# A change to a kernel

A Trainium2 kernel in Tile. Each change is traced through the code before it is run; then its result is given, and at the end why.

## The inputs

From the reference program:

~~~python
kernel_name = 'mk_xattn_ffn_d1_seqx_r2_e051e2'
~~~

The reference program's inputs, by name, type and shape:

~~~text
x: float32 [8, 224, 1024]
ctx_2048: float32 [8, 750, 1024]
itok_BxS_0_1023: int32 [8, 224]
L0_xattn_W_kvc: float32 [1024, 256]
L0_xattn_W_dq: float32 [1024, 384]
L0_xattn_W_uq: float32 [384, 2048]
L0_xattn_W_qr: float32 [384, 1024]
L0_xattn_W_uk: float32 [256, 2048]
L0_xattn_W_kr: float32 [256, 64]
L0_xattn_W_uv: float32 [256, 2048]
L0_xattn_W_o: float32 [2048, 1024]
L0_ffn_weight: float32 [1024, 1024]
L0_ffn_bias: float32 [1024]
~~~

## The kernel

This version passes the check below. Parts that the changes do not touch are left out, as marked.

~~~python
from contextlib import ExitStack
import numpy as np
import concourse.bass as bass
import concourse.tile as tile
from concourse import mybir
from concourse.masks import make_identity
from concourse._compat import with_exitstack
FP = mybir.dt.float32
FR = mybir.dt.float32r
I32 = mybir.dt.int32
U32 = mybir.dt.uint32
AF = mybir.ActivationFunctionType
ALU = mybir.AluOpType
AX = mybir.AxisListType
PSUM = bass.MemoryType.PSUM
B, LQ, LK, D = 8, 224, 750, 1024
H, HD, KVC, QC, R = 16, 128, 256, 384, 64
NTOK = B * LQ
# ... lines 19 to 25 stand in the diff
HQ = GQ // 2
NS = 128
GB = LQ // GQ
SG = 8
NST = NTOK // (GQ * SG)
TROWS = LK + 2 * 8 + 1
MEANROW = LK + 2 * LOOK
SMAX = LK - 1 + LOOK
BLK = 2 * LQ
# ... lines 35 to 44 stand in the diff
NB = NTOK // BLK
NEG = -1e30
LATER = mybir.DependencyInfo(mybir.DependencyClass.NoSync, mybir.DependencyReason.DATA)
EPS = 1e-5
SCALE = float(np.float32(1.0) / np.sqrt(HD + R).astype(np.float32))
@with_exitstack
def tile_window_mla_binary_ffn(
# ... lines 52 to 57 stand in the diff
    w_kvc: bass.AP,
    w_kr: bass.AP,
    w_dq: bass.AP,
    w_uq: bass.AP,
    w_qr: bass.AP,
    w_ukT: bass.AP,
    w_uv: bass.AP,
    w_o: bass.AP,
    w_f: bass.AP,
# ... lines 67 to 73 stand in the diff
):
    nc = tc.nc
    def cast(ap):
        return ap.bitcast(FP)
    def split(hi, lo, src, eng=nc.vector, after=None):
        a = nc.scalar.activation(hi, src, AF.Copy)
        with tc.issue_after(after) if after else ExitStack():
            b = eng.tensor_tensor(lo, src, cast(hi), ALU.subtract)
        return a.ins, b.ins
    def mm3(ps, ah, al, bh, bl, start, stop):
        nc.tensor.matmul(out=ps, lhsT=ah, rhs=bh, start=start, stop=False)
        nc.tensor.matmul(out=ps, lhsT=ah, rhs=bl, start=False, stop=False)
        nc.tensor.matmul(out=ps, lhsT=al, rhs=bh, start=False, stop=stop)
# ... lines 87 to 94 stand in the diff
    qn_d = [dram.tile([H, 128, 2, n * SG * GQ], FP, name=f"qn{s}") for s, n in blocks]
    qr_d = [dram.tile([H * 32, 2, BLK], FP, name=f"qr{n}") for n in range(NB)]
# ... lines 97 to 109 stand in the diff
    epst = const.tile([128, 1], FP, name="epst")
    nc.vector.memset(epst, EPS)
    rest = ctx.enter_context(ExitStack())
    wap = pool(rest, "wa", side="right")
    stgp = pool(rest, "stg", bufs=5, side="right")
    def weights():
        return wap.tile([128, 2, 4096], FR, name="wa", tag="wa")
    def stage():
        return stgp.tile([128, 1024], FR, name="stg", tag="stg")
    def load_weights(dst, src, n, lo=nc.vector):
        for c in range(0, n, 1024):
            raw = cast(stage())
            nc.sync.dma_start(out=raw, in_=src[:, bass.ds(c, 1024)])
            split(dst[0][:, bass.ds(c, 1024)], dst[1][:, bass.ds(c, 1024)], raw, lo)
            yield
    def pieces(t0, m):
        for i, (s, n) in enumerate(blocks):
            lo, hi = max(t0, s * SG * GQ), min(t0 + m, (s + n) * SG * GQ)
            if lo < hi:
                yield i, lo, hi
    def load_qn(i, h):
        n = blocks[i][1] * SG * GQ
# ... lines 132 to 152 stand in the diff
    with ExitStack() as p01:
        xq = pool(p01, "xq")
        uqp = pool(p01, "uqp")
        tpp = pool(p01, "tpp", bufs=2, space=PSUM)
        dqt = weights()
        dq = [dqt[:, i, 0 : NCK * QC] for i in range(2)]
        uq = [uqp.tile([128, 3 * H * HD], FR, name=f"uq{i}") for i in range(2)]
# ... lines 160 to 175 stand in the diff
            ks = pool(p0, "ks", bufs=2)
            kps = pool(p0, "kps", bufs=3, space=PSUM)
            fps = pool(p0, "fps", bufs=3, space=PSUM)
            wk = [kc.tile([128, NCK, KVC + R], FR, name=f"wk{i}") for i in range(2)]
            warm = fps.tile([128, 128], FP, name="warm", tag="f")
            for _ in range(8):
                nc.tensor.matmul(out=warm, lhsT=ones, rhs=ones, start=True, stop=True)
            wkr = kc.tile([128, 2, 96], FP, name="wkr")
            nc.sync.dma_start(out=wkr[:, :, 0:R], in_=w_kr)
            nc.sync.dma_start(out=wkr[:, :, R:], in_=w_kr[:, :, 0 : 96 - R])
            wraw = [cast(stage()) for _ in range(2)]
            for k in range(0, NCK, 2):
                nc.sync.dma_start(out=wraw[k // 4][:, bass.ds(k % 4 * KVC, 2 * KVC)], in_=w_kvc[:, bass.ds(k * KVC, 2 * KVC)])
# ... lines 189 to 195 stand in the diff
                for c in range(4):
                    nc.tensor.transpose(tp[:, c, :], part[:, bass.ts(c, 128)], ident)
                nc.vector.tensor_copy(wTs[i], tp)
            for k, part, wT in zip(range(0, NCK, 2), parts, wTs):
                k2 = slice(k, k + 2)
                split(wk[0][:, k2, 0:KVC], wk[1][:, k2, 0:KVC], part.rearrange("p (k c) -> p k c", c=KVC), nc.gpsimd)
                fold = fps.tile([128, 2, 96], FP, name="fold", tag="f")
                for j in range(2):
                    for c in range(2):
                        nc.tensor.matmul(
                            out=fold[:, j, :], lhsT=wT[:, 2 * j + c, :], rhs=wkr[:, c, :], start=c == 0, stop=c == 1
                        )
                split(wk[0][:, k2, KVC:], wk[1][:, k2, KVC:], fold[:, :, 0:R])
# ... lines 209 to 219 stand in the diff
                yield from load_weights(uq, w_uq, 3 * H * HD)
                segs = kc.tile([NS, NTOK // GQ], I32, name="segs")
                nc.sync.dma_start(out=segs, in_=seg_slot)
                segf = kc.tile([NS, NTOK // GQ], FP, name="segf")
                nc.vector.tensor_scalar(segf, segs, 0.0, float(SMAX), ALU.max, ALU.min)
                nc.vector.tensor_scalar(idx, segf, cslot[:, 0:1], cslot[:, 1:2], ALU.mult, ALU.add)
                yield
                nc.vector.tensor_scalar(segf, segf, cslot[:, 1:2], None, ALU.add)
                low = kc.tile([NS, NTOK // GQ], FP, name="low")
                nc.vector.tensor_scalar(low, segf, float(LOOK), NEG / SCALE, ALU.is_lt, ALU.mult)
                nc.vector.tensor_scalar(segf, segf, float(SMAX), NEG / SCALE, ALU.is_gt, ALU.mult)
                nc.vector.tensor_tensor(negs, low, segf, ALU.add)
                yield
                dd = cslot[:, 3 : 3 + GQ].unsqueeze(1).to_broadcast([NS, LQ // GQ, GQ])
                for b in range(B):
                    sa = kc.tile([NS, LQ], I32, name="sa", bufs=2)
                    nc.sync.dma_start(out=sa, in_=seg_all[:, bass.ts(b, LQ)].to_broadcast([NS, LQ]))
                    tm, m = kc.tile([NS, LQ], FP, name="tm"), kc.tile([NS, LQ], FP, name="m", bufs=2)
                    nc.vector.tensor_scalar(tm, sa, 0.0, None, ALU.is_lt)
                    nc.vector.tensor_scalar(m, sa, float(SMAX), None, ALU.is_gt)
                    nc.vector.tensor_tensor(tm, tm, m, ALU.add)
                    m3 = m.rearrange("p (g q) -> p g q", q=GQ)
                    nc.vector.tensor_scalar(m3, dd, -1.0, cslot[:, 2:3], ALU.mult, ALU.add)
                    nc.vector.tensor_tensor(m, m, tm, ALU.mult)
                    nc.vector.tensor_tensor(m3, m3, dd, ALU.add)
                    nc.sync.dma_start(out=mexp_d[:, bass.ts(b, LQ)], in_=m)
                    yield
            def mean_row(b, kvs):
# ... lines 248 to 263 stand in the diff
                for t in range(NKT):
                    raw = cast(stage())[:, : NCK * KT]
# ... lines 266 to 287 stand in the diff
                nc.gpsimd.tensor_tensor(t1, kr, ropek[:, 0], ALU.mult)
                nc.gpsimd.tensor_tensor(t2[:, :, 0:32], kr[:, :, 32:64], ropek[:, 1, :, 0:32], ALU.mult)
# ... lines 290 to 297 stand in the diff
                pass
            for _ in first:
                pass
        with ExitStack() as p1:
            qw = pool(p1, "qw")
            qs = pool(p1, "qs", bufs=2)
            qps = pool(p1, "qps", bufs=6, space=PSUM)
            qrw = [qw.tile([128, 3 * H * R], FR, name=f"qrw{i}") for i in range(2)]
            ropeq = qw.tile([128, 2, LQ], FP, name="ropeq")
            nc.sync.dma_start(out=ropeq, in_=c_ropeq)
            qr_job = load_weights(qrw, w_qr, 3 * H * R)
            def project(w, width, m, qc):
                ps = qps.tile([128, BLK], FP, name="ps")
                for k in range(3):
                    c = bass.ds(k * width + m * 128, 128)
                    mm3(ps, w[0][:, c], w[1][:, c], qc[0][:, k, :], qc[1][:, k, :], k == 0, k == 2)
                return ps
            def project_rope(n, h4, qc):
                pa = project(qrw, H * R, 2 * h4, qc)
                pb = project(qrw, H * R, 2 * h4 + 1, qc)
                cs, sn = (ropeq[:, i, :].unsqueeze(1).to_broadcast([128, 2, LQ]) for i in range(2))
                ts = [qs.tile([128, 2, LQ], FP, name=f"t{i}", bufs=1) for i in range(4)]
                for t, (p, r) in zip(ts, ((pa, cs), (pb, sn), (pa, sn), (pb, cs))):
                    nc.vector.tensor_tensor(t, p.rearrange("p (b t) -> p b t", b=2), r, ALU.mult)
                st = qs.tile([128, 2, 2, LQ], FP, name="qst")
                nc.gpsimd.tensor_tensor(st[:, 0], ts[0], ts[1], ALU.subtract)
                nc.gpsimd.tensor_tensor(st[:, 1], ts[2], ts[3], ALU.add)
                nc.sync.dma_start(out=qr_d[n][bass.ts(h4, 128)], in_=st.rearrange("p a b t -> p a (b t)"))
            def compress(n, xnT):
                qc = [qw.tile([128, 3, BLK], FR, name=f"qc{i}", bufs=2) for i in range(2)]
                for m in range(3):
                    ps = qps.tile([128, BLK], FP, name="ps")
                    for k in range(NCK):
                        c = bass.ds(k * QC + m * 128, 128)
                        mm3(ps, dq[0][:, c], dq[1][:, c], xnT[0][:, k, :], xnT[1][:, k, :], k == 0, k == NCK - 1)
                    split(qc[0][:, m, :], qc[1][:, m, :], ps)
                    if n == 0:
                        next(mean, None)
                        next(qr_job, None)
                return qc
            qc = compress(0, xnT)
            for n in range(NB):
                if n + 1 < NB:
# ... lines 341 to 347 stand in the diff
                        if n + 2 == NB:
                            ukt = weights()
                            uk = [ukt[:, i, :] for i in range(2)]
                            uk_job = load_weights(uk, w_ukT, H * KVC)
                            kept = []
                            for i in (1, 0):
                                t = xp.tile([128, NCK, BLK], FR, name=f"xnT{i}", tag=f"xnT{i}")
                                t = t.rearrange("p k (i t) -> p k i t", i=2)
                                kept += [t[:, k] for k in range(NCK)]
                    if n == NB - 1 and m < 4:
                        next(uk_job)
                    ps = project(uq, H * HD, m, qc)
                    st = stage()[:, 0 : 2 * BLK].rearrange("p (i t) -> p i t", i=2)
                    w = BLK if n + 1 < NB else LQ
                    split(st[:, 0, :w], st[:, 1, :w], ps[:, :w])
                    if w < BLK:
                        split(kept[m][:, 0, :], kept[m][:, 1, :], ps[:, w:])
                    for i, lo, hi in pieces(n * BLK, w):
                        o = blocks[i][0] * SG * GQ
                        nc.sync.dma_start(
                            out=qn_d[i][m][:, :, lo - o : hi - o], in_=cast(st[:, :, lo - n * BLK : hi - n * BLK])
# ... lines 369 to 374 left out
    pv = ExitStack()
    asm = pool(pv, "asm", bufs=2)
    vpe = pool(pv, "vpe", bufs=2)
    vwin = pool(pv, "vwin", bufs=VWIN)
    pvp = ExitStack()
# ... lines 380 to 405 stand in the diff
            qas[i] = qap.tile([128, 2, H, QB], FP, name="qa")
            for h in range(H):
                qn = kept[h] if i == turns[0] else load_qn(i, h)
                for c in range(2):
                    ps = aps.tile([128, 512], FP, name="b", tag="b")[:, :nt]
                    cols = bass.ds(h * KVC + c * 128, 128)
# ... lines 412 to 428 stand in the diff
            nc.vector.tensor_tensor(
                comp, comp, negs[:, bass.ts(st, SG)].unsqueeze(2).to_broadcast([NS, SG, H]), ALU.add
            )
            cp = apt.tile([128, 128], FP, name="cp", tag="sm")
            nc.tensor.transpose(cp, comp.rearrange("p a h -> p (a h)"), ident)
            yield
            full = [128, 2, HQ, WIN]
            mx = asm.tile(full[:3], FP, name="mx", bufs=1)
            nc.vector.tensor_reduce(mx, slots(cp), AX.X, ALU.max)
            tsc = asm.tile(full, FP, name="tsc", bufs=1)
            nc.vector.tensor_tensor(tsc, slots(cp), mx.unsqueeze(3).to_broadcast(full), ALU.subtract)
            ex = asm.tile(full, FP, name="ex", bufs=1)
            nc.scalar.activation(ex, tsc, AF.Exp, scale=SCALE)
            yield
            sm = asm.tile(full[:3], FP, name="sm", bufs=1)
            nc.vector.tensor_reduce(sm, ex, AX.X, ALU.add)
            nc.vector.reciprocal(sm, sm)
            nc.vector.tensor_tensor(slots(pr), ex, sm.unsqueeze(3).to_broadcast(full), ALU.mult)
            yield
            pp = apt.tile([128, 128], FP, name="pp", tag="sm")
            nc.tensor.transpose(pp, pr, ident)
            pts = asm.tile([NS, 128], FP, name="pts", bufs=1)
            nc.scalar.activation(pts, pp, AF.Copy)
# ... lines 452 to 467 stand in the diff
        wts, qas, gathers = {}, {}, {}
        pending = iter(())
        turns = [len(blocks) - 1] + list(range(len(blocks) - 1))
        groups = [gg for i in turns for gg in range(blocks[i][0] * SG, sum(blocks[i]) * SG)]
        place = {gg: p for p, gg in enumerate(groups)}
        for h, _ in enumerate(absorb(turns[0])):
            if h == H // 2:
                load_qr(groups[0] // GB)
        for i, follow in zip(turns, turns[1:] + [None]):
            s0, ns = blocks[i]
            tok0 = s0 * SG * GQ
            qa = qas.pop(i)
            nxt = iter(()) if follow is None else absorb(follow)
            if follow is None:
                uvt = weights()
                uv = [uvt[:, e, :] for e in range(2)]
                uv_job = load_weights(uv, w_uv, 2 * H * HD)
            done = 1
            next(nxt, None)
            for st in range(s0, s0 + ns):
                comp = asm.tile([NS, SG, H], FP, name="comp")
# ... lines 489 to 510 stand in the diff
                pending = softmax(st, comp)
            for _ in nxt:
                pass
    p2r.close()
    pair = ExitStack()
    final = blocks[-1][0] * SG
    outer = ctx.enter_context(ExitStack())
    vps = pool(pvp, "vps", bufs=7, space=PSUM)
    pet = xp.tile([NS, SHARES, H, GQ], FP, name="xnT1", tag="xnT1")
    pts, mxs = {}, {}
    def prepare(gg, after):
        st, g = gg // SG, gg % SG
        if st not in pts:
            pts[st] = vpe.tile([NS, SG, H], FP, name="pt", bufs=2)
# ... lines 525 to 536 stand in the diff
            if after is not None:
                then.enter_context(tc.issue_after(after))
            nc.vector.tensor_tensor(
                pe, pts[st][:, g, :].unsqueeze(2).to_broadcast([NS, H, GQ]),
                mxs[st][:, g, :].unsqueeze(1).to_broadcast([NS, H, GQ]), ALU.mult,
            )
        return win, pe
    def values(gg):
        win, pe = pes.pop(gg)
# ... lines 546 to 552 stand in the diff
    def get_ready(limit, after):
        nonlocal ready
        while ready < min(limit, NTOK // GQ):
            pes[ready] = prepare(ready, after)
            ready += 1
# ... lines 558 to 563 left out
    for i, (s0, ns) in enumerate(blocks):
        tok0, nt = s0 * SG * GQ, ns * SG * GQ
        g0, g1 = s0 * SG, (s0 + ns) * SG
        if i in (0, len(blocks) - 1):
            pair.close()
            ocp = pool(pair, "oc", side="right")
            if i:
                pel = ocp.tile([NS, NTOK // GQ - final - 4, H, GQ], FP, name="pel")
# ... lines 572 to 574 left out
        for gg in range(g0, g1):
            ahead(min(gg + 3, g1))
            if gg in (1, 3, 5, 7):
                next(pending, None)
            op = ops.pop(gg)
            toks = bass.ds(gg * GQ - tok0, GQ)
            _, done = split(oc[0][:, :, :, toks], oc[1][:, :, :, toks], op)
            n = g1 - g0
            get_ready(g0 + min(n + 3, EARLY + 1 + (gg - g0 + 1) * (n + 5 - EARLY) // n), done)
        get_ready(g1 + (4 if g1 == final else EARLY), done)
        ahead(g1 + 3)
        if i + 1 == len(blocks):
            pv.close()
            px.close()
            wrp = pool(outer, "wrp", bufs=2)
            wpa = pool(outer, "wpa")
            oxl = pool(outer, "oxl")
# ... lines 592 to 600 stand in the diff
                i = order[n]
                if i not in ots:
                    ots[i] = values_slot(slots[n])
                heads = slice(k, k + m)
                raw = oxl.tile([128, 4, 128], FP, name="ov", bufs=4)[:, :m]
                for j, lo, hi in pieces(i * 128, 128):
                    o = blocks[j][0] * SG * GQ
                    nc.sync.dma_start(
                        out=raw[:, :, lo - i * 128 : hi - i * 128], in_=ot_d[j][:, heads, lo - o : hi - o]
                    )
                split(ots[i][:, 0, heads], ots[i][:, 1, heads], raw)
# ... lines 612 to 614 left out
        for h in range(H):
            ps = vps.tile([128, 512], FP, name="v", tag="v")[:, :nt]
            for c in range(2):
                cols = bass.ds(c * H * HD + h * HD, HD)
                mm3(ps, uv[0][:, cols], uv[1][:, cols], oc[0][:, c, h, :nt], oc[1][:, c, h, :nt], c == 0, c == 1)
            so = cast(stage())[:, 0:nt]
            nc.scalar.activation(so, ps, AF.Copy)
            nc.sync.dma_start(out=ot_d[i][:, h], in_=so)
            if i + 1 == len(blocks):
                if h % 2 == 1 and len(wo) < WOA:
                    load_wo(wpa, len(wo), done)
# ... lines 626 to 634 left out
    ftp = pool(ctx, "ftp", bufs=2, space=PSUM)
    cps = pool(ctx, "cps", bufs=3, space=PSUM)
    al = wrp.tile([128, D], FP, name="al", bufs=1)
    asum = wrp.tile([128, NCK], FP, name="asum", bufs=1)
    def load_x(i):
        xts[i] = oxr.tile([128, D], FP, name="xt", bufs=2)
# ... lines 641 to 651 left out
    def residual(i):
        add = nc.vector.tensor_tensor(xts[i], pss[i].rearrange("p a b -> p (a b)"), xts[i], ALU.add)
# ... lines 654 to 663 left out
    x1s, xns, xTs = {}, {}, {}
    def fetch(i):
        x1s[i] = (wrp.tile([128, D], FP, name="x1", tag="raw") if i < 2 else fx.tile([128, D], FP, name="x1", bufs=5))
        nc.sync.dma_start(out=x1s[i], in_=x1_d[i])
    def turn(i):
        xn = xns.pop(i)
        if i == 0:
            xT = [early[:, 0, 8 * e : 8 * e + 8] for e in range(2)]
        else:
            xT = [fx.tile([128, NCK, 128], FR, name=f"xT{e}") for e in range(2)]
        for half in range(2):
            tp = ftp.tile([128, 4, 128], FP, name="tp")
            for k in range(4):
                nc.tensor.transpose(tp[:, k, :], xn[half][:, bass.ts(k, 128)], ident)
            rows = slice(half * 4, half * 4 + 4)
            split(xT[0][:, rows], xT[1][:, rows], tp)
        xTs[i] = xT
    for n, i in enumerate(order):
# ... lines 682 to 688 left out
        if n in (4, 5):
            for k in range(4 * n - 16, 4 * n - 12):
                raw = wrp.tile([128, D], FP, name="raw", tag="raw")
                nc.sync.dma_start(out=raw, in_=w_f[k])
                nc.vector.tensor_reduce(asum[:, k : k + 1], raw, AX.X, ALU.add, apply_absolute_value=True)
        if n == 6:
            diag = wrp.tile([128, NCK, 128], FP, name="diag", tag="raw")
            for k in range(NCK):
                nc.vector.tensor_scalar(diag[:, k], ident, asum[:, k : k + 1], None, ALU.mult)
            for hf in range(2):
                tp = ftp.tile([128, 4, 128], FP, name="tp")
                nc.tensor.matmul(out=tp, lhsT=ones, rhs=diag[:, 4 * hf : 4 * hf + 4, :], start=True, stop=True)
                nc.scalar.activation(al[:, bass.ts(hf, 512)], tp.rearrange("p a b -> p (a b)"), AF.Copy, scale=2.0 / D)
        if n == 9:
            for e in range(2):
# ... lines 704 to 710 stand in the diff
            contract(i, k)
    adds = [residual(i) for i in last]
    pc.close()
    with ExitStack() as pf:
        fx = pool(pf, "fx", bufs=2, side="right")
        fw = pool(pf, "fw", side="right")
        sg = [fw.tile([128, D], FR, name=f"sg{k}") for k in range(NCK)]
        for k in range(NCK):
            wr = fw.tile([128, D], FP, name="wr", bufs=4)
            load = nc.sync.dma_start(out=wr, in_=w_fT[k])
            sign = nc.vector.tensor_scalar(sg[k], wr, 0.0, 0.5, ALU.is_ge, ALU.subtract)
            for add in adds:
                tc.add_manual_dep(add.ins, sign.ins.name, LATER, reason="signs first")
        bs = fw.tile([128, D], FP, name="bs")
        nc.sync.dma_start(out=bs, in_=bias.to_broadcast([128, D]))
# ... lines 726 to 736 stand in the diff
            x1 = x1s.pop(i)
            nc.gpsimd.tensor_tensor(x1, x1, bs, ALU.add)
            end = i == NTT - 1
            cuts = [(0, 512), (512, 256), (768, 256)] if end else [(0, 512), (512, 512)]
            y = fx.tile([128, D], FP, name="y", bufs=3)
            for j, (c, n) in enumerate(cuts):
                if j != 1:
                    yp = cps.tile([128, 2, 512], FP, name="ps")
                ps, c = yp[:, j % 2, :n], bass.ds(c, n)
                for k in range(NCK):
                    for e in range(2):
                        nc.tensor.matmul(
                            out=ps, lhsT=xT[e][:, k], rhs=sg[k][:, c],
                            start=k == 0 and e == 0, stop=k == NCK - 1 and e == 1,
                        )
                nc.vector.tensor_tensor(y[:, c], ps, al[:, c], ALU.mult)
                eng = nc.vector if end else nc.gpsimd
                eng.tensor_tensor(y[:, c], y[:, c], x1[:, c], ALU.add)
                nc.sync.dma_start(out=out[bass.ts(i, 128), c], in_=y[:, c])
def _rope_angles(pos):
    half = R // 2
# ... lines 758 to 778 stand in the diff
        w = np.asarray(w)
        return w.reshape(w.shape[0] // 128, 128, w.shape[1]).transpose(1, 0, 2)
    seg = np.asarray(itok_BxS_0_1023).reshape(NTOK // GQ, GQ)
    slot = np.zeros((NS, NTOK // GQ), seg.dtype)
    for a in range(2):
        slot[a * 64 : a * 64 + HQ * WIN] = np.repeat(seg[:, a * HQ : (a + 1) * HQ], WIN, axis=1).T
    ctx = np.asarray(ctx_2048).reshape(B * NKT, KT, NCK, 128).transpose(0, 3, 2, 1)
    uk = np.asarray(L0_xattn_W_uk).reshape(KVC, H, HD).transpose(2, 1, 0)
# ... lines 787 to 792 stand in the diff
        "w_kvc": chunks(L0_xattn_W_kvc).reshape(128, -1),
        "w_kr": chunks(L0_xattn_W_kr),
        "w_dq": chunks(L0_xattn_W_dq).reshape(128, -1),
        "w_uq": chunks(L0_xattn_W_uq).reshape(128, -1),
        "w_qr": chunks(qr).reshape(128, -1),
        "w_ukT": uk.reshape(128, -1),
        "w_uv": chunks(L0_xattn_W_uv).reshape(128, -1),
        "w_o": chunks(L0_xattn_W_o),
        "w_f": np.asarray(L0_ffn_weight).reshape(NCK, 128, D),
        "w_fT": np.asarray(L0_ffn_weight).T.reshape(NCK, 128, D),
        "bias": np.asarray(L0_ffn_bias).reshape(1, D),
    }
    a.update(_constants())
    return {f"in_{k}": np.ascontiguousarray(v) for k, v in a.items()}
def _build(arrays):
    import concourse.bacc as _bacc
    nc = _bacc.Bacc("TRN2", target_bir_lowering=False, num_devices=1)
    args = [
        nc.dram_tensor(k, v.shape, mybir.dt.from_np(v.dtype), kind="ExternalInput").ap() for k, v in arrays.items()
    ]
    args.append(nc.dram_tensor("out_0", (NTOK, D), FP, kind="ExternalOutput").ap())
# ... lines 814 to 816 left out
def kernel(**inputs):
# ... lines 818 to 820 left out
    return r.results[0]["out_0"].reshape(B, LQ, D)
~~~

## The check

Each version is built for the chip and then run in the instruction-level simulator with its race detector on. The run must end, and the outputs must be finite and agree with the reference within bounds. A version can fail by a data race, a semaphore race, a deadlock, NaN or inf, wrong values, a read of memory that it has not written, or a refusal by the build. The simulator fills memory that was never written with NaN and refuses most reads of bytes that still belong to an earlier tile. Tile gives a tile its slot at its first write; tiles of one tag take their slots in the order in which the code first writes them, while other ready work may be reordered; a deadlock over slots is found when the kernel is built. The race detector takes semaphore waits and drains, with what follows from them, as order. Queue order serves between TensorE's matmuls and transposes, except in the row-tile case below; on another engine it does not order a compute instruction's write after an earlier compute instruction's read, whatever the distance. It also counts as data races, when nothing orders them, two engines on one PSUM bank and 32-partition quadrant, reads included; two matmuls from different row tiles of one tiling mode into one bank and quadrant; and two Pool instructions in which different Q7 cores both read or both write the same 16 partitions, the cores being counted from each operand's start partition. A wait on an engine's compute instruction covers its earlier compute instructions. Most reads of SBUF or PSUM bytes last written under another tensor's name are refused, padding included.

## Change 1, to the kernel above

~~~diff
--- before.py
+++ after.py
@@ -19,7 +19,6 @@
 KT, NKT = 125, 6
 NCK = D // 128
 KW = KVC + R
-WW = 3 * 128
 LOOK = 8
 WIN = LOOK + 1
 GQ = 14
@@ -35,10 +34,10 @@
 TQ = 112
 QB = 3 * SG * GQ
 NTT = NTOK // 128
-AWIN = 8
+AWIN = 5
 RUN = 4
-AHEAD = 3
-VWIN = 16
+AHEAD = 4
+VWIN = 11
 SHARES = 16
 EARLY = 13
 WOA = 2
@@ -52,6 +51,7 @@
     ctx: ExitStack,
     tc: tile.TileContext,
     x: bass.AP,
+    xT: bass.AP,
     ctxT: bass.AP,
     seg_slot: bass.AP,
     seg_all: bass.AP,
@@ -67,7 +67,6 @@
     w_fT: bass.AP,
     bias: bass.AP,
     c_slot: bass.AP,
-    c_mask: bass.AP,
     c_ropek: bass.AP,
     c_ropeq: bass.AP,
     out: bass.AP,
@@ -87,8 +86,8 @@
     def pool(stack, name, bufs=1, **kw):
         return stack.enter_context(tc.tile_pool(name=name, bufs=bufs, reuse_waits="tile", **kw))
     dram = ctx.enter_context(tc.tile_pool(name="dram", bufs=1, space=bass.MemoryType.DRAM))
-    kvt = [dram.tile([TROWS, KW], FP, name=f"kvt{b}") for b in range(B)]
-    kct = [dram.tile([TROWS, KVC], FP, name=f"kct{b}") for b in range(B)]
+    tables = [[dram.tile([TROWS, KW], FP, name=f"keys{i}_{b}") for i in range(2)] for b in range(B)]
+    spans = [(slice(0, KVC), slice(KVC, KW)), (slice(R, KW), slice(0, R))]
     blocks = []
     for n in (2, 3, 3, 3, 3, 2):
         blocks.append((sum(m for _, m in blocks), n))
@@ -97,13 +96,14 @@
     pt_d = [dram.tile([NS, SG * H], FP, name=f"pt{s}") for s in range(NST)]
     mexp_d = dram.tile([NS, NTOK], FP, name="mexp_d")
     ot_d = [dram.tile([128, H, n * SG * GQ], FP, name=f"ot{s}") for s, n in blocks]
+    st_d = [dram.tile([1, 2, BLK], FP, name=f"st{n}") for n in range(NB)]
     x1_d = [dram.tile([128, D], FP, name=f"x1_{i}") for i in range(NTT)]
     const = pool(ctx, "const")
     ident = const.tile([128, 128], FP, name="ident")
     make_identity(nc, ident)
     ones = const.tile([128, 128], FP, name="ones")
     nc.vector.memset(ones, 1.0)
-    cslot = const.tile([NS, 3 + GQ], FP, name="cslot")
+    cslot = const.tile([NS, 3 + GQ + HQ], FP, name="cslot")
     nc.gpsimd.dma_start(out=cslot, in_=c_slot)
     idx = const.tile([NS, NTOK // GQ], U32, name="idx")
     negs = const.tile([NS, NTOK // GQ], FP, name="negs")
@@ -132,21 +132,26 @@
         qn = stage()[:, 0 : 2 * n].rearrange("p (i t) -> p i t", i=2)
         nc.sync.dma_start(out=cast(qn), in_=qn_d[i][h])
         return qn
-    def layernorm(p, xt, rows, xn=None):
+    def moments(p, xt, rows, mean, rstd):
         stats = p.tile([128, 2, 6], FP, name="stats")
-        for s in range(2):
-            nc.vector.bn_stats(stats[:rows, s, :], xt[:, bass.ts(s, 512)])
+        for e in range(2):
+            nc.vector.bn_stats(stats[:rows, e, :], xt[:, bass.ts(e, 512)])
         mv = p.tile([128, 2], FP, name="mv")
         nc.vector.bn_aggr(mv[:rows], stats[:rows].rearrange("p a b -> p (a b)"))
+        if mean is not None:
+            nc.vector.tensor_copy(mean, mv[:rows, 0:1])
+        nc.scalar.activation(rstd, mv[:rows, 1:2], AF.Sqrt, bias=epst[:rows])
+        nc.vector.reciprocal(rstd, rstd)
+        return mv
+    def layernorm(p, xt, xn=None):
         rstd = p.tile([128, 1], FP, name="rstd")
-        nc.scalar.activation(rstd[:rows], mv[:rows, 1:2], AF.Sqrt, bias=epst[:rows])
-        nc.vector.reciprocal(rstd[:rows], rstd[:rows])
+        mv = moments(p, xt, 128, None, rstd)
         if xn is None:
-            whole = p.tile([rows, D], FP, name="xn")
-            nc.vector.tensor_scalar(whole, xt, mv[:rows, 0:1], rstd[:rows], ALU.subtract, ALU.mult)
+            whole = p.tile([128, D], FP, name="xn")
+            nc.vector.tensor_scalar(whole, xt, mv[:, 0:1], rstd, ALU.subtract, ALU.mult)
             return [whole[:, bass.ts(e, 512)] for e in range(2)]
         for e in range(2):
-            nc.vector.tensor_scalar(xn[e], xt[:, bass.ts(e, 512)], mv[:rows, 0:1], rstd[:rows], ALU.subtract, ALU.mult)
+            nc.vector.tensor_scalar(xn[e], xt[:, bass.ts(e, 512)], mv[:, 0:1], rstd, ALU.subtract, ALU.mult)
         return xn
     px = ctx.enter_context(ExitStack())
     xp = pool(px, "xp")
@@ -160,16 +165,26 @@
         def norm_block(n):
             xnT = [xp.tile([128, NCK, BLK], FR, name=f"xnT{i}", tag=f"xnT{i}") for i in range(2)]
             yield xnT
+            both = xq.tile([TQ, 2, BLK // TQ], FP, name="both")
             for s in range(BLK // TQ):
                 xt = cast(stage())[:TQ]
-                (nc.gpsimd if n else nc.sync).dma_start(out=xt, in_=x[bass.ds(n * BLK + s * TQ, TQ), :])
-                xn = layernorm(xq, xt, TQ)
-                for half in range(2):
-                    tp = tpp.tile([128, 4, TQ], FP, name="tp", tag="tp")
-                    for k in range(4):
-                        nc.tensor.transpose(tp[:, k, :], xn[half][:, bass.ts(k, 128)], ident[:TQ, :TQ])
-                    cols, rows = bass.ts(s, TQ), slice(half * 4, half * 4 + 4)
-                    split(xnT[0][:, rows, cols], xnT[1][:, rows, cols], tp)
+                nc.sync.dma_start(out=xt, in_=x[bass.ds(n * BLK + s * TQ, TQ), :])
+                moments(xq, xt, TQ, both[:, 0, s : s + 1], both[:, 1, s : s + 1])
+                yield
+            nc.sync.dma_start(out=st_d[n][0].rearrange("i (s p) -> p i s", p=TQ), in_=both)
+            mb = xq.tile([128, 2, BLK], FP, name="mb")
+            nc.sync.dma_start(
+                out=mb.rearrange("p i t -> p (i t)"),
+                in_=st_d[n].rearrange("o i t -> o (i t)").to_broadcast([128, 2 * BLK]),
+            )
+            mean, rstd = (mb[:, i, :].unsqueeze(1).to_broadcast([128, 2, BLK]) for i in range(2))
+            for k in range(0, NCK, 2):
+                t = cast(stage())[:, : 2 * BLK]
+                nc.sync.dma_start(out=t, in_=xT[n][:, bass.ds(k * BLK, 2 * BLK)])
+                t = t.rearrange("p (k t) -> p k t", k=2)
+                nc.gpsimd.tensor_tensor(t, t, mean, ALU.subtract)
+                nc.vector.tensor_tensor(t, t, rstd, ALU.mult)
+                split(xnT[0][:, k : k + 2], xnT[1][:, k : k + 2], t)
                 yield
         with ExitStack() as p0:
             kc = pool(p0, "kc")
@@ -189,7 +204,7 @@
             ropek = kc.tile([KT, 2, NKT, R], FP, name="ropek")
             parts = [wraw[k // 4][:, bass.ds(k % 4 * KVC, 2 * KVC)] for k in range(0, NCK, 2)]
             wTs = [kc.tile([128, 4, 128], FP, name=f"wT{i}") for i in range(2)]
-            wT = xq.tile([128, 8, 128], FP, name="xn")
+            wT = xq.tile([128, 8, 128], FP, name="mb")
             wTs += [wT[:, 0:4], wT[:, 4:8]]
             for i, part in enumerate(parts):
                 tp = (tpp if i < 2 else fps).tile([128, 4, 128], FP, name="tp", tag="tp" if i < 2 else "f")
@@ -209,11 +224,10 @@
             zero = kc.tile([LOOK, KW], FP, name="zero")
             nc.vector.memset(zero, 0.0)
             def pads(b):
-                for t in (kvt[b], kct[b]):
-                    w = t.shape[1]
-                    nc.sync.dma_start(out=t[0:LOOK, :], in_=zero[:, :w])
-                    nc.sync.dma_start(out=t[LOOK + LK : MEANROW, :], in_=zero[:, :w])
-                nc.sync.dma_start(out=kvt[b][MEANROW : MEANROW + 1, KVC:], in_=zero[0:1, KVC:])
+                for t, (_, rope) in zip(tables[b], spans):
+                    nc.sync.dma_start(out=t[0:LOOK, :], in_=zero)
+                    nc.sync.dma_start(out=t[LOOK + LK : MEANROW, :], in_=zero)
+                    nc.sync.dma_start(out=t[MEANROW : MEANROW + 1, rope], in_=zero[0:1, 0:R])
             def jobs():
                 nc.sync.dma_start(out=ropek, in_=c_ropek)
                 yield from load_weights(dq, w_dq, NCK * QC)
@@ -248,16 +262,18 @@
                 ksum = xq.tile([KT, KVC], FP, name="ksum")
                 nc.vector.tensor_reduce(ksum, kvs[:, :, 0:KVC].rearrange("p t c -> p c t"), AX.X, ALU.add)
                 yield
-                mp = tpp.tile([128, KVC], FP, name="mp", tag="tp")
-                nc.tensor.matmul(out=mp, lhsT=ones[:KT, :], rhs=ksum, start=True, stop=True)
-                mrow = xq.tile([1, KVC], FP, name="mrow")
-                nc.scalar.activation(mrow, mp[0:1, :], AF.Copy, scale=1.0 / LK)
-                nc.gpsimd.dma_start(out=kvt[b][MEANROW : MEANROW + 1, 0:KVC], in_=mrow)
-                nc.gpsimd.dma_start(out=kct[b][MEANROW : MEANROW + 1, :], in_=mrow)
+                mp = tpp.tile([128, 2], FP, name="mp", tag="tp")
+                for c in range(2):
+                    nc.tensor.matmul(out=mp[:, c : c + 1], lhsT=ksum[:, bass.ts(c, 128)], rhs=ones[:KT, 0:1], start=True, stop=True)
+                mean = xq.tile([128, 2], FP, name="mean")
+                nc.scalar.activation(mean, mp, AF.Copy, scale=1.0 / LK)
+                for t, (kv, _) in zip(tables[b], spans):
+                    nc.gpsimd.dma_start(out=t[MEANROW : MEANROW + 1, kv].rearrange("o (c p) -> p (o c)", p=128), in_=mean)
                 yield
             job = jobs()
             mean = iter(())
             first = norm_block(0)
+            starts = [(b, t) for b in (B - 3, B - 2) for t in (1, 4)] + [(B - 1, t) for t in (0, 2, 3, 4)]
             xnT = next(first)
             for b in range(B):
                 kvs = ks.tile([KT, NKT, KW], FP, name="kvs")
@@ -266,22 +282,23 @@
                     load = nc.sync.dma_start(out=raw, in_=ctxT[b * NKT + t])
                     ch = ks.tile([128, NCK * KT], FR, name="ch")
                     cl = ks.tile([128, NCK * KT], FR, name="cl")
-                    parts = split(ch, cl, raw)
+                    halves = split(ch, cl, raw)
                     ps = kps.tile([KT, KVC + R], FP, name="kvp")
                     for k in range(NCK):
                         c = bass.ts(k, KT)
                         mm3(ps, ch[:, c], cl[:, c], wk[0][:, k, :], wk[1][:, k, :], k == 0, k == NCK - 1)
                     nc.scalar.activation(kvs[:, t, 0 : KVC + R], ps, AF.Copy)
                     with ExitStack() as after:
-                        for ins in (load.ins, *parts):
+                        for ins in (load.ins, *halves):
                             after.enter_context(tc.issue_after(ins))
-                        next(job, None)
+                        if t % 2:
+                            next(job, None)
                         if t == 3:
                             pads(b)
+                        if (b, t) in starts:
+                            next(first)
                     if t == 2:
                         next(mean, None)
-                    if (b, t) in ((B - 2, 1), (B - 2, 4), (B - 1, 1), (B - 1, 3)):
-                        next(first)
                 kr = kvs[:, :, KVC : KVC + R]
                 t1 = ks.tile([KT, NKT, R], FP, name="t1", bufs=1)
                 t2 = ks.tile([KT, NKT, R], FP, name="t2", bufs=1)
@@ -290,8 +307,9 @@
                 nc.gpsimd.tensor_tensor(t2[:, :, 32:64], kr[:, :, 0:32], ropek[:, 1, :, 32:64], ALU.mult)
                 nc.gpsimd.tensor_tensor(kr, t1, t2, ALU.add)
                 keys = slice(LOOK, LOOK + LK)
-                nc.gpsimd.dma_start(out=kvt[b][keys, :].rearrange("(t p) c -> p t c", p=KT), in_=kvs)
-                nc.gpsimd.dma_start(out=kct[b][keys, :].rearrange("(t p) c -> p t c", p=KT), in_=kvs[:, :, 0:KVC])
+                nc.gpsimd.dma_start(out=tables[b][0][keys, :].rearrange("(t p) c -> p t c", p=KT), in_=kvs)
+                for to, at in zip(spans[1], spans[0]):
+                    nc.gpsimd.dma_start(out=tables[b][1][keys, to].rearrange("(t p) c -> p t c", p=KT), in_=kvs[:, :, at])
                 mean = mean_row(b, kvs)
                 next(mean)
             for _ in job:
@@ -341,7 +359,7 @@
                     nxt = norm_block(n + 1)
                     xnT = next(nxt)
                 for m in range(H):
-                    if n + 1 < NB and m % 2 == 0:
+                    if n + 1 < NB:
                         next(nxt, None)
                     if n + 1 < NB and m == 13:
                         qn = compress(n + 1, xnT)
@@ -380,26 +398,20 @@
     apt = pool(pvp, "apt", bufs=1, space=PSUM)
     with ExitStack() as p2:
         awin = pool(p2, "awin")
-        awt = pool(p2, "awt", bufs=5)
-        aps = pool(p2, "aps", bufs=5, space=PSUM)
-        asp = pool(p2, "asp", bufs=2, space=PSUM)
-        maskt = awin.tile([64 + GQ, LQ], FP, name="maskt")
-        nc.gpsimd.dma_start(out=maskt[64:], in_=c_mask)
-        wins = [awin.tile([NS, WW], FP, name=f"win{i}") for i in range(AWIN)]
-        for win in wins:
-            nc.gpsimd.memset(win[:, KW + GQ :], 0.0)
-            nc.gpsimd.tensor_copy(win[:, KW : KW + GQ], cslot[:, 3 : 3 + GQ])
+        awt = pool(p2, "awt", bufs=3)
+        aps = pool(p2, "aps", bufs=4, space=PSUM)
+        asp = pool(p2, "asp", bufs=3, space=PSUM)
+        query = cslot[:, 3 + GQ :].unsqueeze(1).to_broadcast([NS, RUN * H, HQ])
         qrt, qrs = [], {}
         def load_qr(b):
             i = len(qrs) % 2
             if len(qrt) == i:
                 qr = xp.tile([128, NCK, BLK], FR, name=f"xnT{1 - i}", tag=f"xnT{1 - i}")
                 qrt.append(qr.rearrange("p k (e t) -> p (k e) t", e=2))
-                nc.vector.tensor_copy(qrt[i][64 : 64 + GQ], maskt[64:].unsqueeze(1).to_broadcast([GQ, H, LQ]))
             n, off = b * LQ // BLK, b * LQ % BLK
             src = qr_d[n].rearrange("(h r) a t -> r h a t", r=32)
-            for a in range(2):
-                nc.sync.dma_start(out=cast(qrt[i][bass.ds(a * 32, 32)]), in_=src[:, :, a, bass.ds(off, LQ)])
+            for a in range(4):
+                nc.sync.dma_start(out=cast(qrt[i][bass.ds(a * 32, 32)]), in_=src[:, :, a % 2, bass.ds(off, LQ)])
             qrs[b] = cast(qrt[i])
         def absorb(i):
             nt = blocks[i][1] * SG * GQ
@@ -412,17 +424,21 @@
                     mm3(ps, uk[0][:, cols], uk[1][:, cols], qn[:, 0, :], qn[:, 1, :], True, True)
                     nc.scalar.activation(qas[i][:, c, h, :nt], ps, AF.Copy)
                 yield
-        def window(gg):
-            win = wins[place[gg] % AWIN]
-            gathers[place[gg]] = nc.gpsimd.indirect_dma_start(
-                win[:, :KW], None, kvt[gg // GB], bass.IndirectOffsetOnAxis(ap=idx[:, gg : gg + 1], axis=0)
-            )
-            tp = aps.tile([128, 512], FP, name="b", tag="b")[:, :WW]
-            for c in range(3):
-                nc.tensor.transpose(tp[:, bass.ts(c, 128)], win[:, bass.ts(c, 128)], ident)
-            wt = awt.tile([128, 3, NS], FP, name="wt")
-            nc.vector.tensor_copy(wt.rearrange("p c s -> p (c s)"), tp)
-            return wt
+        def windows(gg):
+            win = awin.tile([NS, 2 * KW], FP, name="win", bufs=AWIN)
+            for i in range(2):
+                gathers[place[gg] + i] = nc.gpsimd.indirect_dma_start(
+                    win[:, bass.ts(i, KW)], None, tables[gg // GB][i],
+                    bass.IndirectOffsetOnAxis(ap=idx[:, gg + i : gg + i + 1], axis=0),
+                )
+            wt = awt.tile([128, 5, NS], FP, name="wt")
+            for c, n in ((0, 3), (3, 2)):
+                tp = aps.tile([128, 512], FP, name="b", tag="b")[:, : n * NS]
+                for k in range(n):
+                    nc.tensor.transpose(tp[:, bass.ts(k, NS)], win[:, bass.ts(c + k, 128)], ident)
+                nc.vector.tensor_copy(wt[:, c : c + n].rearrange("p c s -> p (c s)"), tp)
+            for i in range(2):
+                wts[gg + i] = wt, i
         def slots(t):
             return t.rearrange("p (a s) -> p a s", a=2)[:, :, : HQ * WIN].rearrange("p a (q j) -> p a q j", j=WIN)
         def softmax(st, comp):
@@ -452,16 +468,16 @@
             nc.sync.dma_start(out=pt_d[st], in_=pts)
             yield
         def score(sp, gg, qa, tok0):
-            wt = wts.pop(gg)
+            wt, i = wts.pop(gg)
+            rope = bass.ts(i, R)
             for c in range(3):
-                k = 128 if c < 2 else 64 + GQ
                 for a in range(2):
+                    half = bass.ts(a, 64)
                     if c < 2:
-                        q = qa[:, c, :, bass.ds(gg * GQ - tok0 + a * HQ, HQ)]
+                        w, q = wt[:, 3 * i + c, half], qa[:, c, :, bass.ds(gg * GQ - tok0 + a * HQ, HQ)]
                     else:
-                        q = qrs[gg // GB][:k, :, bass.ds(gg % GB * GQ + a * HQ, HQ)]
-                    half = bass.ts(a, 64)
-                    nc.tensor.matmul(out=sp[half], lhsT=wt[:k, c, half], rhs=q, start=c == 0, stop=c == 2)
+                        w, q = wt[rope, 2, half], qrs[gg // GB][rope, :, bass.ds(gg % GB * GQ + a * HQ, HQ)]
+                    nc.tensor.matmul(out=sp[half], lhsT=w, rhs=q, start=c == 0, stop=c == 2)
         pr = asm.tile([128, NS], FP, name="pr", bufs=1)
         nc.gpsimd.memset(pr[:, 63:64], 0.0)
         nc.gpsimd.memset(pr[:, NS - 1 : NS], 1.0)
@@ -489,22 +505,25 @@
                 for g in range(0, SG, RUN):
                     gg = st * SG + g
                     b, p = gg // GB, place[gg]
-                    for n in groups[p : p + RUN + AHEAD]:
+                    for n in groups[p : p + RUN + AHEAD : 2]:
                         if n not in wts:
-                            wts[n] = window(n)
+                            windows(n)
                     if gg % GB == 0 and p + GB < len(groups):
                         load_qr(groups[p + GB] // GB)
                     if follow is None:
                         next(uv_job, None)
-                    sp = asp.tile([NS, RUN, H, HQ], FP, name="sp")
-                    for e in range(RUN):
-                        score(sp[:, e], gg + e, qa, tok0)
-                    for _ in range(2):
+                    if g == 0:
+                        sps = [asp.tile([NS, RUN, H, HQ], FP, name="sp") for _ in range(2)]
+                    for i in range(2):
+                        for e in range(i, RUN, 2):
+                            score(sps[i][:, (g + e) // 2], gg + e, qa, tok0)
                         next(pending, None)
-                    nc.vector.tensor_reduce(
-                        comp[:, g : g + RUN, :].rearrange("p a h -> p (a h)"),
-                        sp.rearrange("p e h q -> p (e h) q"), AX.X, ALU.max,
-                    )
+                        if g + RUN == SG:
+                            own = asm.tile([NS, RUN * H, HQ], FP, name="own", bufs=1)
+                            nc.vector.tensor_tensor(own, sps[i].rearrange("p e h q -> p (e h) q"), query, ALU.mult)
+                            nc.vector.tensor_reduce(
+                                comp[:, i::2, :], own.rearrange("p (a h) q -> p a h q", a=RUN), AX.X, ALU.add
+                            )
                     while done * ns * SG < H * (gg + RUN - s0 * SG):
                         next(nxt, None)
                         done += 1
@@ -525,12 +544,12 @@
             nc.sync.dma_start(out=pts[st].rearrange("p g h -> p (g h)"), in_=pt_d[st])
             mxs[st] = vpe.tile([NS, SG, GQ], FP, name="mx", bufs=2)
             nc.sync.dma_start(out=mxs[st].rearrange("p g q -> p (g q)"), in_=mexp_d[:, bass.ts(st, SG * GQ)])
-        win = vwin.tile([NS, KVC], FP, name="win")
+        win = vwin.tile([NS, KW], FP, name="win")
         with ExitStack() as then:
             if gg < VWIN:
                 then.enter_context(tc.issue_after(gathers[NTOK // GQ - 1 - 24 - 2 * (VWIN - gg)].ins))
             nc.gpsimd.indirect_dma_start(
-                win, None, kct[gg // GB], bass.IndirectOffsetOnAxis(ap=idx[:, gg : gg + 1], axis=0)
+                win, None, tables[gg // GB][1], bass.IndirectOffsetOnAxis(ap=idx[:, gg : gg + 1], axis=0)
             )
         pe = pet[:, gg % SHARES] if gg < final + 4 else pel[:, gg - final - 4]
         with ExitStack() as then:
@@ -546,7 +565,7 @@
         op = vps.tile([128, 512], FP, name="v", tag="v")[:, : 2 * H * GQ]
         op = op.rearrange("p (c h q) -> p c h q", c=2, h=H)
         for c in range(2):
-            nc.tensor.matmul(out=op[:, c], lhsT=win[:, bass.ts(c, 128)], rhs=pe, start=True, stop=True)
+            nc.tensor.matmul(out=op[:, c], lhsT=win[:, bass.ds(R + c * 128, 128)], rhs=pe, start=True, stop=True)
         return op
     ready, made = 0, 0
     pes, ops = {}, {}
@@ -592,9 +611,15 @@
             wo, ots, xts, pss = {}, {}, {}, {}
             def load_wo(p, k, after=None):
                 wo[k] = [p.tile([128, D], FR, name=f"wo{k}_{e}") for e in range(2)]
-                raw = wrp.tile([128, D], FP, name="raw", tag="raw")
-                nc.sync.dma_start(out=raw, in_=w_o[:, k, :])
-                split(wo[k][0], wo[k][1], raw, after=after)
+                if k < WOA or k % 2 == 0:
+                    raw = wrp.tile([128, D], FP, name="raw", tag="raw")
+                    nc.sync.dma_start(out=raw, in_=w_o[:, k, :])
+                    split(wo[k][0], wo[k][1], raw, after=after)
+                    return
+                for c in (slice(0, 512), slice(512, 1024)):
+                    raw = oxl.tile([128, 4, 128], FP, name="ov", bufs=4).rearrange("p h t -> p (h t)")
+                    nc.sync.dma_start(out=raw, in_=w_o[:, k, c])
+                    split(wo[k][0][:, c], wo[k][1][:, c], raw, after=after)
             def values_slot(s):
                 return (oxr if s == 2 else oxl).tile([128, 2, H, 128], FR, name=f"ot{s}", tag=f"ot{s}")
             def load_part(n, k, m):
@@ -704,7 +729,7 @@
                 fetch(e)
     early = values_slot(0)
     for i in range(2):
-        xns[i] = layernorm(wrp, x1s[i], 128, [oxl.tile([128, 512], FP, name="ov", bufs=4) for _ in range(2)])
+        xns[i] = layernorm(wrp, x1s[i], [oxl.tile([128, 512], FP, name="ov", bufs=4) for _ in range(2)])
     turn(0)
     for k in range(H):
         for i in last:
@@ -726,11 +751,11 @@
         with tc.issue_after(sign.ins), tc.issue_after(load.ins):
             turn(1)
             fetch(2)
-            xns[2] = layernorm(fx, x1s[2], 128)
+            xns[2] = layernorm(fx, x1s[2])
         for i in range(NTT):
             if 0 < i < NTT - 2:
                 fetch(i + 2)
-                xns[i + 2] = layernorm(fx, x1s[i + 2], 128)
+                xns[i + 2] = layernorm(fx, x1s[i + 2])
             if 0 < i < NTT - 1:
                 turn(i + 1)
             xT = xTs.pop(i)
@@ -758,21 +783,21 @@
     inv = np.float32(1.0) / np.float32(10000.0) ** (np.arange(half, dtype=np.float32) / np.float32(half))
     return (pos.astype(np.float32)[..., None] * inv.astype(np.float32)).astype(np.float64)
 def _constants():
-    c_slot = np.zeros((NS, 3 + GQ), np.float32)
+    c_slot = np.zeros((NS, 3 + GQ + HQ), np.float32)
     c_slot[:, 1] = MEANROW
     for q in range(GQ):
         p = np.arange(WIN) + q // HQ * 64 + q % HQ * WIN
         c_slot[p, 0] = 1.0
         c_slot[p, 1] = np.arange(WIN)
         c_slot[p, 3 + q] = 1.0
+        c_slot[p, 3 + GQ + q % HQ] = 1.0
     c_slot[NS - 1, 2] = 1.0
-    c_mask = np.where(np.arange(LQ) % GQ == np.arange(GQ)[:, None], 0.0, -(2.0**100)).astype(np.float32)
     ang = _rope_angles(np.arange(LK).reshape(NKT, KT).T)
     c, s = np.cos(ang), np.sin(ang)
     c_ropek = np.stack([np.concatenate([c, c], -1), np.concatenate([-s, s], -1)], 1).astype(np.float32)
     ang = np.tile(_rope_angles(np.arange(LQ)).T, (4, 1))
     c_ropeq = np.stack([np.cos(ang), np.sin(ang)], 1).astype(np.float32)
-    return {"c_slot": c_slot, "c_mask": c_mask, "c_ropek": c_ropek, "c_ropeq": c_ropeq}
+    return {"c_slot": c_slot, "c_ropek": c_ropek, "c_ropeq": c_ropeq}
 def _arrays(x, ctx_2048, itok_BxS_0_1023, L0_xattn_W_kvc, L0_xattn_W_dq, L0_xattn_W_uq, L0_xattn_W_qr,
             L0_xattn_W_uk, L0_xattn_W_kr, L0_xattn_W_uv, L0_xattn_W_o, L0_ffn_weight, L0_ffn_bias):
     def chunks(w):
@@ -787,6 +812,7 @@
     qr = np.asarray(L0_xattn_W_qr).reshape(QC, 4, 4, 2, 32).transpose(0, 1, 3, 2, 4).reshape(QC, H * R)
     a = {
         "x": np.asarray(x).reshape(NTOK, D),
+        "xT": np.asarray(x).reshape(NB, BLK, NCK, 128).transpose(0, 3, 2, 1).reshape(NB, 128, NCK * BLK),
         "ctxT": ctx.reshape(B * NKT, 128, NCK * KT),
         "seg_slot": slot,
         "seg_all": seg.reshape(1, NTOK),
~~~

### Trace

1. The hunks, in order.
- Constants: `WW` goes; `AWIN` 5, `AHEAD` 4, `VWIN` 11. New input `xT`; `c_mask` goes.
- `kvt`/`kct` become `tables[b][0..1]`, both `[TROWS, 320]`; table 0 is kv|rope, table 1 rope|kv. New DRAM `st_d`; `cslot` gains 7 columns.
- `layernorm` splits off `moments`; `norm_block` sends statistics through `st_d` to `mb` and normalises `xT` in stage tiles.
- `wT` takes tag `mb`; `pads` and `mean_row` write both tables; `job` advances on odd `t`; `first` advances 8 times.
- `next(nxt)` on every `m`.
- Attention: PSUM `aps` 4, `asp` 3; `windows` gathers two groups; `load_qr` fills 128 partitions; rope matmul has K=64; masked sum replaces max.
- `vwin` tiles widen to 320; `load_wo` uses tag `ov` for odd `k` ≥ `WOA`; host constants.

2. `norm_block`. It now yields 1+4+4 times. For block 0, `starts` holds 8 entries; for later blocks `m`=0..7 finish all 8 before `compress` at `m == 13`. `both` is `[112,2,4]`, with all 8 columns written by `moments`. The store `"i (s p) -> p i s"` places token `s*112+p` at row `i`, covering 2×448 elements once. `xT[n]` has layout `[p, k, t]`, and slices of 896 columns are two `k` chunks. `mean` broadcasts over `k`. The Pool subtract has all operands at partition 0, and VectorE and ScalarE instructions sit between successive uses. The DRAM round trip runs through a pool tile, so Tile emits the waits.

3. Do the one-element runs fit a DMA? The `st_d` store has 112×8 = 896 elements; the mean-row store has 256. The Trainium skill, "DMA: Bandwidth & Descriptors", says a non-contiguous last dimension lowers to one descriptor per element, with a limit of 65,535 per engine on HWDGE. Both counts are far under it. Whether the builder objects to such patterns, the Trainium skill does not say.

4. Tag `mb` with one buffer. `wT` is first written by the early `tensor_copy(wTs[i], tp)` and last read by the `fold` matmuls. `mb` of block 0 is written at `(B-1, 0)`, long after. Sizes are 4096 and 3584 bytes, so the slot is 4096, and no cycle over the slot arises.

5. `job` gets 24 advances in the loop against 3+6+2+8 = 19 printed yields; the drain loop covers any remainder. Stage tiles are each consumed before the yield that follows them.

6. Table coverage. Rows 0–7 and 758–765 get `zero` over the full 320 columns. Rows 8–757 get `kvs`: table 1 receives columns 64:320 from 0:256 and 0:64 from 256:320. Row 766 gets its rope part from `pads` and its kv part from `mean`. In `mean_row`, `mp[:, c]` is `ksum[:, chunk].T @ ones`; each matmul is a single group with `start=True`, so the second clears bits only and the first column's data stays. `"o (c p) -> p (o c)"` puts `mean[p, c]` at column `c*128+p`, as required.

7. `windows`. `groups` runs in multiples of 8, so `p` is a multiple of 4 and the stride-2 walk names even groups; `gg` and `gg+1` share batch `gg // 16`. `win` columns: 0:256 kv of `gg`, 256:320 rope of `gg`, 320:384 rope of `gg+1`, 384:640 kv of `gg+1`. After transposition chunks 0,1 serve `i=0`, chunks 3,4 serve `i=1` (`3 * i + c`), and chunk 2 holds the two ropes on partitions 0–63 and 64–127. `load_qr` repeats both rope halves at partitions 64–127 through `a % 2`, which matches `rope = bass.ts(i, R)`.

8. `wt` slots with `bufs=3`. At `p=0` the slice `groups[0:8:2]` calls `windows` for offsets 0, 2, 4, 6: four `wt` tiles before any `score`. At `p=4` offsets 8, 10 are added while 4, 6 are live: four again. The old code had 7 windows in flight on `awt` `bufs=5`, a larger excess, so the mechanism needs tracing. Copies for offset 6 wait for the slot of offset 0, released after `score` for groups 0 and 1. Those scores need `wt` 0, `qa`, `qrs` and `sps`, none of which depends on offset 6. Offset 6 holds two `tp` tiles of tag `b` meanwhile, out of 4; `absorb` tiles of that tag written earlier are evacuated by ScalarE, and those written later wait without blocking the scores, since `qa` of this block precedes them. With ready work reordered, the scores run first and free the slot.

9. `sps` slots. Two tiles per stage on 3 buffers, first written in the order `sps[0]`, `sps[1]`. The next stage's `sps[1]` waits for the `own` multiply on this stage's `sps[0]`, which needs only earlier scores. Index `(g + e) // 2` gives 0,1 then 2,3, matching `comp[:, i::2, :]`. Banks: `tpp` has closed with `p01`; 1+4+3 = 8. The inner `for i in range(2)` overwrites the block index, but `follow`, `s0`, `ns` and `qa` are taken beforehand and the outer loop reassigns `i`.

10. Row tiles in one bank. The Trainium skill, "PSUM — Partial Sum Buffer", says different row tiles may not reach one bank at once. Rope matmuls for `i=0` use rows 0–63 and write only `sps[0]`; those for `i=1` use rows 64–127 and write only `sps[1]`. Two live tiles hold separate banks. Within a bank the K=128 and K=64 matmuls belong to different tiling modes. When a slot passes from an `i=1` tile to an `i=0` tile, the first write waits on the VectorE read, which waited on the earlier matmuls. Each group's three matmuls per half complete before the next `start=True` in those quadrants.

11. Masked sum. `query[p, q % 7]` is 1 where slot `p` belongs to query `q`; `sp` is fully written and finite, so the sum selects the slot's own score. Slots 63 and 127 give 0 and lie outside `slots`. `own` is written and read on VectorE under Tile's waits.

12. Values phase. The gather takes 320 columns of table 1, and the matmul reads `R + c*128`, the kv part. `gathers` keys 103−2·(11−gg) run 81..101, all filled by `place[gg] + i`. Space: `vwin` 11×1280 = 14080 bytes against 16384; `awin` 12800 against about 13184; `awt` 7680 both; `own` adds 1792. The attention phase does not grow.

13. `load_wo` with tag `ov`: each 512-column half is loaded and split at once, so slots free in order. The callers for `k ≥ 2` are left out.

14. No fault follows from the printed lines. The riskiest new access is the rope matmul from two row tiles, closed by `sps = [asp.tile(...) for _ in range(2)]` with `score(sps[i]...)`. Next come the four `wt` tiles on three slots and the element-wise DMAs. The forecast is a pass.

Verdict before the run: it passes the check (chance of passing: 66 in 100).

### Result

The version passed the check.

## Why change 1 passed

A near version failed with a data race:

~~~text
PsumBankConflict: PSUM bank conflict (core 0): PE WRITE(sp_4567) and the earlier PE WRITE(sp_4567) both use PSUM bank 6, partitions 0-31, and nothing orders them: the earlier instruction is PE instruction #2487 and engine PE is only synchronized with PE instructions through #2470. PSUM collision: two Tensor Engine matmuls from different row tiles (stationary operands at SBUF partitions 0 and 64, tiling mode 64x64) write the same PSUM bank quadrant (partitions 0-63 and 0-63) without ordering. The PE array runs different row tiles of one tiling mode concurrently; on trn2 this is NRT error 1004 (PSUM_COLLISION) at 4 or more fp32 columns per matmul and silently wrong sums at 1-2 columns.
[cut]
~~~

From that version to this one:

~~~diff
--- before.py
+++ after.py
@@ -400,6 +400,6 @@
         awin = pool(p2, "awin")
         awt = pool(p2, "awt", bufs=3)
-        aps = pool(p2, "aps", bufs=5, space=PSUM)
-        asp = pool(p2, "asp", bufs=2, space=PSUM)
+        aps = pool(p2, "aps", bufs=4, space=PSUM)
+        asp = pool(p2, "asp", bufs=3, space=PSUM)
         query = cslot[:, 3 + GQ :].unsqueeze(1).to_broadcast([NS, RUN * H, HQ])
         qrt, qrs = [], {}
@@ -513,14 +513,16 @@
                     if follow is None:
                         next(uv_job, None)
-                    sp = asp.tile([NS, RUN, H, HQ], FP, name="sp")
-                    for e in range(RUN):
-                        score(sp[:, e], gg + e, qa, tok0)
-                    for _ in range(2):
+                    if g == 0:
+                        sps = [asp.tile([NS, RUN, H, HQ], FP, name="sp") for _ in range(2)]
+                    for i in range(2):
+                        for e in range(i, RUN, 2):
+                            score(sps[i][:, (g + e) // 2], gg + e, qa, tok0)
                         next(pending, None)
-                    own = asm.tile([NS, RUN * H, HQ], FP, name="own", bufs=1)
-                    nc.vector.tensor_tensor(own, sp.rearrange("p e h q -> p (e h) q"), query, ALU.mult)
-                    nc.vector.tensor_reduce(
-                        comp[:, g : g + RUN, :].rearrange("p a h -> p (a h)"), own, AX.X, ALU.add
-                    )
+                        if g + RUN == SG:
+                            own = asm.tile([NS, RUN * H, HQ], FP, name="own", bufs=1)
+                            nc.vector.tensor_tensor(own, sps[i].rearrange("p e h q -> p (e h) q"), query, ALU.mult)
+                            nc.vector.tensor_reduce(
+                                comp[:, i::2, :], own.rearrange("p (a h) q -> p a h q", a=RUN), AX.X, ALU.add
+                            )
                     while done * ns * SG < H * (gg + RUN - s0 * SG):
                         next(nxt, None)
~~~

The riskiest place is the rope matmul in `score`. With `rope = bass.ts(i, R)` and `R` = 64, `wt[rope, 2, half]` starts at SBUF partition 0 for even groups and at 64 for odd ones. These are two row tiles, the message's "tiling mode 64x64". The rule stands in the message and in the Trainium skill, "PSUM — Partial Sum Buffer": different row tiles of one tiling mode may not write one bank and quadrant without ordering. The two sources agree.

The near version ran `score(sp[:, e], gg + e, qa, tok0)` for four groups into one `sp`. That tile holds 4×16×7 = 448 fp32 columns, one bank. By the message's 64x64 mode, stationary partitions 0 and 64 and output partitions 0-63, the pair on `sp_4567` is the `a == 0` rope matmuls of an even and an odd group. Each writes 112 columns, above the message's threshold of 4 for error 1004.

This version closes it with `sps = [asp.tile([NS, RUN, H, HQ], FP, name="sp") for _ in range(2)]` and `for e in range(i, RUN, 2)`. Each tile takes one parity, and two live tiles hold separate banks. A slot that changes parity is rewritten only after the VectorE `own` multiply, which waited on the earlier matmuls. The starting kernel also shared one `sp`, but every `lhsT=wt[:k, c, half]` there started at partition 0. The chip was not run.

The trace in hindsight. Step 10 decided it, by the right cause: one parity per `sps` tile, with slot reuse ordered through the VectorE read.

Step 12's "The attention phase does not grow" is true only with `vwin` counted. Its own figures give −384 (`awin`) + 0 (`awt`) + 1792 (`own`) = +1408 bytes per partition, before counting `vwin`. Only the 2304 bytes that `vwin` gives up bring the sum to −896.

Step 13 rested on left-out callers of `load_wo`. Step 8 rested on the scheduler running scores first, and step 3 left the builder's treatment of one-element DMA runs open. The pass settles those for the build and the simulator: four `wt` tiles on three slots do not deadlock, and the DMAs are accepted. Step 3 also held the mean-row store to the HWDGE limit, although `nc.gpsimd.dma_start` issues it, which is the software path.

To carry over. When a change gives matmuls a contraction of 64 rows whose operands start at different SBUF partitions (0 and 64), list which PSUM tile each one writes. Confirm that no bank and quadrant receives both row tiles of one tiling mode without a wait or an explicit drain between them, including when a slot is reused.
